# A change to a kernel

A Trainium2 kernel in raw Bass. Each change is traced through the code before it is run; then its result is given, and at the end why.

## The inputs

The reference program's inputs, by name, type and shape:

~~~text
x: float32 [64, 256, 256]
ctx_768: float32 [64, 120, 192]
L0_xattn_Wq: float32 [256, 256]
L0_xattn_Wk: float32 [192, 256]
L0_xattn_Wv: float32 [192, 256]
L0_xattn_Wo: float32 [256, 256]
L0_xattn_bo: float32 [256]
L0_ffn_ln1_g: float32 [256]
L0_ffn_ln1_b: float32 [256]
L0_ffn_w1: float32 [1024, 256]
L0_ffn_b1: float32 [1024]
L0_ffn_ln2_g: float32 [1024]
L0_ffn_ln2_b: float32 [1024]
L0_ffn_w2: float32 [256, 1024]
L0_ffn_b2: float32 [256]
~~~

## The kernel

This version passes the check below. Parts that the changes do not touch are left out, as marked.

~~~python
from contextlib import ExitStack
import numpy as np
import concourse.bass as bass
from concourse import mybir
P = 128
ALU = mybir.AluOpType
ACT = mybir.ActivationFunctionType
AX = mybir.AxisListType
F32 = mybir.dt.float32
F16 = mybir.dt.float16
BF16 = mybir.dt.bfloat16
HEADS = 8
LN_EPS = 1e-5
QMAX = 127.0
CLIP = 1e-5
MAGIC = 12582912.0
HALF_ONE = 1536.0
SUM_SCALE = 1.0 / 64.0
MAGIC_H = MAGIC + float(0x6600)
def live(b, n):
    return not isinstance(b, int) or 0 <= b < n
def after(eng, sem, count):
    if not (isinstance(count, int) and count <= 0):
        eng.wait_ge(sem, count)
def steps(eng, first, last, skew_first, skew_last, body, unroll=2, aside={}):
    skew_last -= (skew_last - skew_first) % unroll
    for i in range(first, skew_first):
        body(i, i % unroll)
        if i in aside:
            aside[i]()
    with eng.Fori(skew_first, skew_last - unroll + 1, unroll) as i:
        for n in range(unroll):
            body(i + n, n)
    for i in range(skew_last, last):
        body(i, i % unroll)
        if i in aside:
            aside[i]()
def xattn_ffn(nc, x, x_t, ctx_t_in, wq, wk, wv, wo, bo, ln1_g, ln1_b, w1, b1, ln2_g, ln2_b, w2, b2, out):
    NB, ROWS, D = x.shape
    KV = ctx_t_in.shape[3]
    F = w1.shape[2]
    T = ROWS // P
    C = D // P
    FC = F // P
    HD = D // HEADS
# ... lines 46 to 51 left out
    with ExitStack() as ctx:
        def sb(name, shape, dt=F32, scope=ctx):
            return scope.enter_context(nc.sbuf_tensor(name, shape, dt))
        def sem(name):
            return ctx.enter_context(nc.semaphore(name))
        banks = ctx.enter_context(nc.psum_tensor("banks", [P, 8, 512], F32))
        bank = [banks[:, n, :] for n in range(4)]
        pair_a = banks[:, 4:6, :]
        pair_b = banks[:, 6:8, :]
        ident_h = sb("ident_h", [P, P], F16)
# ... lines 62 to 65 left out
        spread = sb("spread", [P, C * T, HC, 32], F16)
# ... lines 67 to 70 left out
        head_sel = sb("head_sel", [P, T * C, KV], F16)
        wq_c = sb("wq_c", [P, C, D])
        wo_sb = sb("wo_sb", [P, C, D])
        w_kv = sb("w_kv", [P, 3, D])
        bo_bc = sb("bo_bc", [P, D])
        neg_half = sb("neg_half", [P, 2 * T])
        w1_t = sb("w1_t", [P, C, F], BF16)
# ... lines 78 to 83 stand in the diff
        b2_bc = sb("b2_bc", [P, D])
        eps_t = sb("eps_t", [P, T])
        inv_d3 = sb("inv_d3", [P, T])
        hq = sb("hq", [P, 4, T, D], BF16)
        h_t = sb("h_t", [P, NB, T * C, P], BF16)
        h_dq = sb("h_dq", [P, NB, T])
# ... lines 90 to 99 left out
        b2_done = sem("b2_done")
        s_const = sem("s_const")
# ... lines 102 to 176 left out
        nm_part = sb("nm_part", [P, 2, HC, 32], F16)
        nm_t = sb("nm_t", [P, 2, P], F16)
        inv_sum = sb("inv_sum", [P, 2, P])
        inv_hi = sb("inv_hi", [P, 2, P], F16)
        inv_part = sb("inv_part", [P, 2, P], F16)
        o_t = sb("o_t", [P, 2, C, ROWS])
        xr = sb("xr", [P, 4, T, D])
        h = sb("h", [P, 4, T, D])
# ... lines 185 to 191 left out
        w2_sum = sb("w2_sum", [P, D], BF16)
        neg_one = sb("neg_one", [P, P], F16)
# ... lines 194 to 197 left out
        g_r = sb("g_r", [P, 2, T])
        g_max = sb("g_max", [P, 4, T])
        g_inv = sb("g_inv", [P, 2, T])
        g_qs = sb("g_qs", [P, 2, T])
        g_dq = sb("g_dq", [P, 4, T])
# ... lines 203 to 220 left out
        gr_done = sem("gr_done")
        g_centred = sem("g_centred")
        g_affine = sem("g_affine")
# ... lines 224 to 226 left out
        gqs_done = sem("gqs_done")
        gdq_done = sem("gdq_done")
        gq_done = sem("gq_done")
        gt_ps = sem("gt_ps")
        gt_done = sem("gt_done")
# ... lines 232 to 237 stand in the diff
        x_in = sb("x_in", [P, 2, T, D], scope=early_mem)
        xt = sb("xt", [P, 2, C, ROWS], scope=early_mem)
        x_sq = sb("x_sq", [P, 2, T, D], BF16, scope=early_mem)
        r_bc = sb("r_bc", [P, 2, ROWS], scope=early_mem)
        ctx_t = sb("ctx_t", [P, 2, 2, KV], scope=early_mem)
        w1_raw = sb("w1_raw", [P, C, F], scope=early_mem)
        w2_raw = sb("w2_raw", [P, FC, D], scope=early_mem)
        b1_row = sb("b1_row", [1, F], scope=early_mem)
        b1_part = sb("b1_part", [1, 3, F], BF16, scope=early_mem)
        wq_sb = sb("wq_sb", [P, C, D], scope=early_mem)
        early_mem.close()
        ffn_mem = ctx.enter_context(ExitStack())
        g2_bc = sb("g2_bc", [P, F], scope=ffn_mem)
        b2n_bc = sb("b2n_bc", [P, F], scope=ffn_mem)
        bias_st = sb("bias_st", [P, 2, P], BF16, scope=ffn_mem)
        g = sb("g", [P, 2, T, F], scope=ffn_mem)
        gn_low = sb("gn_low", [P, 2, T, F + 4], scope=ffn_mem)
        late_mem = ExitStack()
        probs = sb("probs", [KV, 2, HC, C, ROWS], scope=late_mem)
        q_t = sb("q_t", [P, 2, C, ROWS], scope=late_mem)
        k_t = sb("k_t", [P, 2, C, KV], scope=late_mem)
        v_sb = sb("v_sb", [KV, 4, D], scope=late_mem)
        o_raw = sb("o_raw", [P, 2, C, ROWS], scope=late_mem)
# ... lines 261 to 267 stand in the diff
        gn = [a[:, :, 0:F] for a in gn_rows]
        gn_floor = [a[:, :, F:F + 1] for a in gn_rows]
        gn_floored = [a[:, :, 0:F + 1] for a in gn_rows]
# ... lines 271 to 283 stand in the diff
            return min(b, NB) if isinstance(b, int) else b
        with nc.Block() as block:
            @block.sync
            def _(sp):
                def load_rows():
                    for dst, src in ((g1_bc, ln1_g), (b1n_bc, ln1_b), (b2_bc, b2)):
                        sp.dma_start(dst[:, :], src.rearrange("(a n) -> a n", a=1).to_broadcast([P, D])).then_inc(rows_load, 16)
                def load_bias():
                    sp.dma_start(b1_row[:, :], b1.rearrange("(a n) -> a n", a=1)).then_inc(b1_load, 16)
                def load_weight(n):
                    part = slice(n % 4 * F * C // 4, (n % 4 + 1) * F * C // 4)
                    raw, src = ((w1_raw, w1), (w2_raw, w2))[n // 4]
                    sp.dma_start(raw[:, :, :].rearrange("p a n -> p (a n)")[:, part],
                                 src.rearrange("p a n -> p (a n)")[:, part]).then_inc(w_load, 16)
                def store_bias():
                    sp.wait_ge(s_b1, 4)
                    for row, parts in ((0, 3), (3, 2), (5, 1)):
                        sp.dma_start(b1_rows[row:row + parts].rearrange("(a r) n -> a (r n)", a=1),
                                     b1_part[0:1, 0:parts, :].rearrange("a r n -> a (r n)")).then_inc(bias_stored, 16)
                def place_bias():
                    sp.wait_ge(bias_stored, 16 * 3)
                    for k in range(HC):
                        sp.dma_start(bias_mov[32 * k:32 * k + NBIAS, :], b1_rows[:, :]).then_inc(bias_load, 16)
                def load_last():
                    sp.dma_start(wo_sb[:, :, :], wo.rearrange("(c p) n -> p c n", p=P)).then_inc(s_load, 16)
                    sp.dma_start(bo_bc[:, :], bo.rearrange("(a n) -> a n", a=1).to_broadcast([P, D])).then_inc(s_load, 16)
                def load_gains():
                    sp.wait_ge(x_ssq, NB * T)
                    for dst, src in ((g2_bc, ln2_g), (b2n_bc, ln2_b)):
                        sp.wait_ge(kvq_ps, NB)
                        sp.dma_start(dst[:, :], src.rearrange("(a n) -> a n", a=1).to_broadcast([P, F])).then_inc(gains_loaded, 16)
                aside = {-3: load_last, 0: load_rows, W_STEP - 1: load_bias, W_STEP + 9: store_bias, W_STEP + 10: place_bias, NB - 1: load_gains}
                aside.update({W_STEP + n: (lambda n=n: load_weight(n)) for n in range(8)})
                def store_r(b, q):
                    sp.wait_ge(r_done, b + 1)
                    sp.dma_start(r_rows[b].rearrange("(p t) -> p t", t=T), x_r[:, q, :]).then_inc(r_stored[q], 16)
                def turn_rows(b, r):
                    sp.wait_ge(hq_cast, b + 1)
                    sp.dma_start(h_t[:, b, :, :], hq[:, r, :, :].rearrange("p t n -> p (t n)"), transpose=True).then_inc(turned[r], 16)
                def attn(i, n):
# ... lines 324 to 328 left out
                    if live(b, NB):
                        after(sp, q_done, b - 1)
                        sp.dma_start(ctx_t[:, q, :, :], ctx_t_in[b]).then_inc(ctx_loaded[q], 16)
                        after(sp, h_centred, b - 5)
                        sp.dma_start(xt[:, q, :, :], x_t[b]).then_inc(xt_loaded[q], 16)
                    b = i + 5
                    if live(b, NB):
                        after(sp, x_ssq, (b - 1) * T)
                        sp.dma_start(x_in[:, q, :, :], x[b].rearrange("(t p) n -> p t n", p=P)).then_inc(x_loaded[q], 16)
# ... lines 338 to 344 left out
                    if live(b, NB):
                        after(sp, x1_stored[r], (b - r) * 4)
                        sp.dma_start(xr[:, r, :, :], x[b].rearrange("(t p) n -> p t n", p=P)).then_inc(xr_loaded[r], 16)
                    b, r = i - 3, (n + 1) % 4
                    if live(b, NB):
                        sp.wait_ge(b2_done, b + 1)
                        sp.dma_start(out[b].rearrange("(t p) n -> p t n", p=P), xr[:, r, :, :]).then_inc(x1_stored[r], 16)
                    b = i + 3
                    if live(b, NB):
                        sp.wait_ge(r_stored[q], (b - q) * 8 + 16)
                        sp.dma_start(r_bc[:, q, :], r_rows[b].rearrange("(a n) -> a n", a=1).to_broadcast([P, ROWS])).then_inc(r_loaded[q], 16)
                steps(sp, A0, NB + 5, L0, L1, attn, 4, aside)
# ... lines 357 to 362 stand in the diff
                    pool.memset(m[:, :], 0.0).then_inc(s_id, 1)
                    pool.wait_ge(s_id, 2 * n + 1)
                    pool.affine_select(out=m[:, :], in_=m[:, :], compare_op=ALU.not_equal, fill=1.0,
                                       base=0, pattern=[[-1, P]], channel_multiplier=1).then_inc(s_id, 1)
                for m, value in ((neg_half, -0.5), (eps_t, LN_EPS), (inv_d3, 1.0 / D ** 3)):
                    pool.memset(m[:, :], value).then_inc(s_const, 1)
                pool.memset(bias_row[:, :, :, :], 0.0).then_inc(s_const, 1)
# ... lines 370 to 382 left out
                pool.wait_ge(s_const, N_CONST)
                def bias_here():
                    pool.wait_ge(s_load, 16 * 2)
                def round_weight(m):
                    raw = (w1_raw, w2_raw)[m]
                    pool.wait_ge(mean_done, 2)
                    pool.tensor_scalar(raw[:, :, :], raw[:, :, :], w_inv[:, m:m + 1], MAGIC, ALU.mult, ALU.add).then_inc(w_rounded, 1)
                def split_scales(m):
# ... lines 391 to 394 left out
                    pool.tensor_copy(bias_row[:, v, :, 0:3], h_inv[:, v, :].unsqueeze(3).to_broadcast([P, n, T, 3])).then_inc(split_chain, 1)
# ... lines 396 to 398 left out
                    pool.tensor_copy(bias_row[:, v, :, 3:5], h_res[:, v, :].unsqueeze(3).to_broadcast([P, n, T, 2])).then_inc(split_chain, 1)
# ... lines 400 to 405 left out
                def add_bo(b, r):
                    pool.wait_ge(xr_loaded[r], (b - r) * 4 + 16)
                    pool.tensor_tensor(xr[:, r, :, :], xr[:, r, :, :], bo_bc[:, :].unsqueeze(1).to_broadcast([P, T, D]),
                                       ALU.add).then_inc(xr_done, 1)
                def add_b2(b, r):
                    pool.wait_ge(h_centred, b + 1)
                    pool.tensor_tensor(xr[:, r, :, :], xr[:, r, :, :], b2_bc[:, :].unsqueeze(1).to_broadcast([P, T, D]),
                                       ALU.add).then_inc(b2_done, 1)
                def quantise(b, r):
# ... lines 415 to 417 left out
                    for t in range(T):
                        last = pool.tensor_scalar(h[:, r, t, :], h[:, r, t, :], h_qs[:, q, t:t + 1], MAGIC,
                                                  ALU.mult, ALU.add)
                    last.then_inc(hq_done, 1)
                def attn(i, n):
                    p, q = n % 2, 1 - n % 2
                    b = i + 3
                    if live(b, NB):
                        pool.wait_ge(x_ssq, b * T + T)
                        pool.tensor_tensor(x_var[:, q, :], x_dev[:, q, :], inv_d3[:, :], ALU.mult).then_inc(r_chain, 1)
                        pool.wait_ge(r_chain, b * 2 + 1)
                        pool.tensor_tensor(x_ve[:, q, :], x_var[:, q, :], eps_t[:, :], ALU.add).then_inc(r_chain, 1)
# ... lines 430 to 438 left out
                    b = i - 2
                    if live(b, NB):
                        after(pool, h_affine, b - 1)
                        pool.wait_ge(f_ve_done, b + 1)
                        pool.tensor_tensor(f_r[:, p, :], f_ve[:, p, :], neg_half[:, 0:T], ALU.pow).then_inc(f_r_done, 1)
# ... lines 444 to 449 stand in the diff
                    b = j - 1
                    if live(b, NB):
                        if live(j, NB):
                            pool.wait_ge(g_affine, j * T + T)
# ... lines 454 to 464 stand in the diff
                        pool.wait_ge(gve_done, b + 1)
# ... lines 466 to 474 stand in the diff
                    pool.tensor_tensor(f_r[:, m % 2, :], f_ve[:, m % 2, :], neg_half[:, 0:T], ALU.pow).then_inc(f_r_done, 1)
                steps(pool, A0, NB, L0, L1, attn, 4, aside)
                add_bo(NB - 1, 3)
                add_b2(NB - 3, 1)
                ffn(-1, 3)
                power(NB - 2, 2)
                ffn(0, 0)
                quantise(NB - 3, 1)
                add_b2(NB - 2, 2)
                ffn(1, 1)
                power(NB - 1, 3)
                quantise(NB - 2, 2)
                add_b2(NB - 1, 3)
                ffn(2, 2)
                quantise(NB - 1, 3)
# ... lines 490 to 502 stand in the diff
                for c in range(C * T):
                    dve.memset(sum_sel[:, c, SR * c:SR * (c + 1)], SUM_SCALE).then_inc(s_const, 1)
                dve.wait_ge(wq_sum, 1)
                dve.wait_ge(wq_load, 16)
                for c in range(C):
                    dve.scalar_tensor_tensor(out=wq_c[:, c, :], in0=bank[1][:, 0:D], scalar=-1.0 / D, in1=wq_sb[:, c, :],
                                             op0=ALU.mult, op1=ALU.add).then_inc(wq_centred, 1)
                dve.wait_ge(s_map, 5)
                dve.tensor_reduce(head_row[:, :], head_map[:, :, :], AX.X, ALU.add).then_inc(s_head, 1)
                dve.tensor_reduce(part_sign[:, :], part_sel[:, :], AX.X, ALU.add).then_inc(s_head, 1)
                dve.wait_ge(s_head, 2)
                dve.tensor_copy(head_sel[:, :, :], head_row[:, :].unsqueeze(2).to_broadcast([P, T * C, KV])).then_inc(s_head, 1)
                def rows_here():
                    dve.wait_ge(rows_load, 16 * 3)
                def magnitude(n):
# ... lines 518 to 520 left out
                    dve.tensor_reduce(w_abs[:, part, m:m + 1], w[:, part * C * F // 2:(part + 1) * C * F // 2], AX.X, ALU.add,
                                      apply_absolute_value=True).then_inc(mag_done, 1)
                def mean_magnitude():
                    dve.wait_ge(mag_sum, 1)
                    dve.tensor_scalar(w_mean[:, :], bank[2][:, 0:2], 1.0 / (F * D), CLIP, ALU.mult, ALU.max).then_inc(mean_done, 1)
                    dve.wait_ge(mean_done, 1)
                    dve.reciprocal(w_inv[:, :], w_mean[:, :]).then_inc(mean_done, 1)
                    dve.tensor_scalar(w_out[:, :], w_mean[:, 1:2], 1.0 / QMAX, None, ALU.mult).then_inc(w_out_done, 1)
# ... lines 529 to 542 left out
                def invert_scales(n):
                    v = slice(SPLIT[n], SPLIT[n + 1])
                    dve.wait_ge(hq_done, SPLIT[n + 1])
                    dve.tensor_scalar(h_dq[:, v, :], h_dq[:, v, :], w_mean[:, 0:1], None, ALU.mult).then_inc(scale_done, 1)
                    dve.wait_ge(scale_done, n + 1)
                    dve.reciprocal(h_inv[:, v, :], h_dq[:, v, :]).then_inc(scale_inv, 1)
                def split_last():
# ... lines 550 to 552 left out
                    dve.tensor_copy(bias_row[:, v, :, 0:3], h_inv[:, v, :].unsqueeze(3).to_broadcast([P, n, T, 3])).then_inc(last_split, 1)
# ... lines 554 to 556 left out
                    dve.tensor_copy(bias_row[:, v, :, 3:5], h_res[:, v, :].unsqueeze(3).to_broadcast([P, n, T, 2])).then_inc(last_split, 1)
# ... lines 558 to 566 left out
                def attn(i, n):
                    p, q = n % 2, 1 - n % 2
                    r1, r2 = (n + 1) % 4, (n + 2) % 4
                    b = i - 2
                    if live(b, NB):
                        dve.wait_ge(xr_done, b + 1)
                        dve.wait_ge(y_ps, b + 1)
                        dve.tensor_tensor(xr[:, r2, :, :], y_p, xr[:, r2, :, :], ALU.add).then_inc(x1_done, 1)
                    b = i + 1
                    if live(b, NB):
                        after(dve, nmt_ps, b - 1)
                        dve.wait_ge(max_ps, b + 1)
                        dve.tensor_reduce(nm_part[:, q, :, 0:T * C], s_p, AX.X, ALU.max, negate=True).then_inc(max_done, 1)
                    b = i - 1
                    if live(b, NB):
                        after(dve, split_done, b - 1)
                        dve.wait_ge(sum_ps, b + 1)
                        dve.reciprocal(inv_sum[:, q, :], sum_p).then_inc(inv_done, 1)
# ... lines 585 to 591 left out
                    if live(b, NB):
                        after(dve, spread_ps, b - 1)
                        dve.wait_ge(hi_done, b + 1)
                        dve.scalar_tensor_tensor(out=inv_part[:, q, :], in0=inv_hi[:, q, :], scalar=part_sign[:, 0:1],
                                                 in1=inv_sum[:, q, :], op0=ALU.mult, op1=ALU.add).then_inc(split_done, 1)
                    b = i - 3
                    if live(b, NB):
# ... lines 599 to 602 left out
                        for t in range(T):
                            last = dve.scalar_tensor_tensor(out=h[:, r1, t, :], in0=h[:, r1, t, :],
# ... lines 605 to 615 left out
                    if live(b, NB):
# ... lines 617 to 619 left out
                        dve.tensor_tensor(o_t[:, q, :, :], spread_p, o_raw[:, q, :, :], ALU.mult).then_inc(on_done, 1)
                    b = i - 2
                    if live(b, NB):
                        dve.wait_ge(x1_aggr, b + 1)
                        dve.tensor_scalar(f_ve[:, p, :], f_mv[:, p, :, 1], 1.0 + LN_EPS, LN_EPS * LN_EPS,
                                          ALU.mult, ALU.add).then_inc(f_ve_done, 1)
                    b = i - 3
                    if live(b, NB):
                        dve.wait_ge(h_affine, b + 1)
                        dve.tensor_reduce(h_max[:, q, :], h[:, r1, :, :], AX.X, ALU.max,
                                          apply_absolute_value=True).then_inc(h_maxed, 1)
                    b = i - 2
                    if live(b, NB):
                        after(dve, hq_cast, b - 3)
                        for t in range(T):
                            last = dve.scalar_tensor_tensor(out=h[:, r2, t, :], in0=xr[:, r2, t, :],
                                                            scalar=f_mv[:, p, t, 0:1], in1=g1_bc[:, :],
                                                            op0=ALU.subtract, op1=ALU.mult)
                            if t == 0 and live(i - 3, NB):
                                after(dve, hq_done, i - 4)
                                dve.wait_ge(h_maxed, i - 2)
                                dve.tensor_scalar(h_cl[:, q, :], h_max[:, q, :], CLIP, 1.0 / QMAX,
                                                  ALU.max, ALU.mult).then_inc(h_clipped, 1)
                        last.then_inc(h_centred, 1)
                    b = i - 3
                    if live(b, NB):
                        if not live(i - 2, NB):
                            dve.wait_ge(h_maxed, b + 1)
                            dve.tensor_scalar(h_cl[:, q, :], h_max[:, q, :], CLIP, 1.0 / QMAX,
                                              ALU.max, ALU.mult).then_inc(h_clipped, 1)
                        dve.wait_ge(h_clipped, b + 1)
                        dve.reciprocal(h_qs[:, q, :], h_cl[:, q, :]).then_inc(h_scaled, 1)
                    b = i + 2
                    if live(b, NB):
# ... lines 654 to 656 left out
                        dve.tensor_tensor(q_t[:, p, :, :].rearrange("p m (t n) -> p m t n", t=T),
                                          q_p.rearrange("p m (t n) -> p m t n", t=T),
                                          r_bc[:, p, :].rearrange("p (n t) -> p t n", t=T).unsqueeze(1).to_broadcast([P, C, T, P]),
                                          ALU.mult).then_inc(q_done, 1)
                def centre(j, n):
                    p = n % 2
                    dve.wait_ge(gnm_done, j + 1)
                    after(dve, gt_ps, (j - 3) * T)
                    for t in range(T):
                        dve.scalar_tensor_tensor(out=gn[n][:, t, :], in0=g[:, p, t, :], scalar=g_nm[:, p, t:t + 1],
                                                 in1=g2_bc[:, :], op0=ALU.add, op1=ALU.mult).then_inc(g_centred, 1)
                    if isinstance(j, int) and j < 4:
                        dve.memset(gn_floor[n], CLIP).then_inc(floor_set, 1)
                def ffn(j, n, centred=False):
# ... lines 671 to 673 left out
                    dve.wait_ge(gr_done, j + 1)
                    for t in range(T):
                        dve.wait_ge(g_centred, j * T + t + 1)
                        dve.scalar_tensor_tensor(out=gn[n][:, t, :], in0=gn[n][:, t, :], scalar=g_r[:, p, t:t + 1],
                                                 in1=b2n_bc[:, :], op0=ALU.mult, op1=ALU.add).then_inc(g_affine, 1)
# ... lines 679 to 681 left out
                    dve.wait_ge(g_affine, j * T + T)
                    dve.tensor_reduce(g_max[:, n, :], gn_floored[n], AX.X, ALU.max,
                                      apply_absolute_value=True).then_inc(g_maxed, 1)
                    after(dve, gqs_done, j - 1)
                    dve.wait_ge(g_maxed, j + 1)
                    dve.reciprocal(g_inv[:, p, :], g_max[:, n, :]).then_inc(g_inverted, 1)
                def add_y(b, r):
                    dve.wait_ge(xr_done, b + 1)
                    dve.wait_ge(y_ps, b + 1)
                    dve.tensor_tensor(xr[:, r, :, :], y_p, xr[:, r, :, :], ALU.add).then_inc(x1_done, 1)
                def invert(b, r):
# ... lines 693 to 695 left out
                    dve.reciprocal(inv_sum[:, p, :], sum_p).then_inc(inv_done, 1)
                def split(b, r):
# ... lines 698 to 700 left out
                    dve.scalar_tensor_tensor(out=inv_part[:, p, :], in0=inv_hi[:, p, :], scalar=part_sign[:, 0:1],
                                             in1=inv_sum[:, p, :], op0=ALU.mult, op1=ALU.add).then_inc(split_done, 1)
                def weigh(b, r):
# ... lines 704 to 707 left out
                    dve.tensor_tensor(o_t[:, p, :, :], spread_p, o_raw[:, p, :, :], ALU.mult).then_inc(on_done, 1)
                def statistics(b, r):
# ... lines 710 to 719 left out
                    dve.tensor_scalar(f_ve[:, p, :], f_mv[:, p, :, 1], 1.0 + LN_EPS, LN_EPS * LN_EPS,
                                      ALU.mult, ALU.add).then_inc(f_ve_done, 1)
                def centre_h(b, r):
                    p = r % 2
                    dve.wait_ge(hq_cast, b - 3)
                    for t in range(T):
                        last = dve.scalar_tensor_tensor(out=h[:, r, t, :], in0=xr[:, r, t, :],
                                                        scalar=f_mv[:, p, t, 0:1], in1=g1_bc[:, :],
                                                        op0=ALU.subtract, op1=ALU.mult)
                    last.then_inc(h_centred, 1)
                def affine_h(b, r):
# ... lines 731 to 733 left out
                    for t in range(T):
                        last = dve.scalar_tensor_tensor(out=h[:, r, t, :], in0=h[:, r, t, :],
                                                        scalar=f_r[:, p, t:t + 1], in1=b1n_bc[:, :],
                                                        op0=ALU.mult, op1=ALU.add)
                    last.then_inc(h_affine, 1)
                    dve.wait_ge(h_affine, b + 1)
                    dve.tensor_reduce(h_max[:, p, :], h[:, r, :, :], AX.X, ALU.max,
                                      apply_absolute_value=True).then_inc(h_maxed, 1)
                    dve.wait_ge(hq_done, b - 1)
                    dve.wait_ge(h_maxed, b + 1)
                    dve.tensor_scalar(h_cl[:, p, :], h_max[:, p, :], CLIP, 1.0 / QMAX,
                                      ALU.max, ALU.mult).then_inc(h_clipped, 1)
                    dve.wait_ge(h_clipped, b + 1)
                    dve.reciprocal(h_qs[:, p, :], h_cl[:, p, :]).then_inc(h_scaled, 1)
                steps(dve, A0, NB - 1, L0, L1, attn, 4, aside)
# ... lines 749 to 756 left out
                centre(0, 0)
                add_y(NB - 2, 2)
                ffn(0, 0, True)
# ... lines 760 to 764 left out
                centre(1, 1)
                weigh(NB - 1, 3)
                ffn(1, 1, True)
                add_y(NB - 1, 3)
                statistics(NB - 1, 3)
                affine_h(NB - 2, 2)
                centre_h(NB - 1, 3)
                ffn(2, 2)
                affine_h(NB - 1, 3)
# ... lines 774 to 780 stand in the diff
                act.dma_start(w_kv[:, 0, :], wk[0:P, :]).then_inc(kv_load, 16)
                act.dma_start(w_kv[:, 1, :], wv[0:P, :]).then_inc(kv_load, 16)
                act.dma_start(w_kv[0:HALF, 2, :], wk[P:P + HALF, :]).then_inc(kv_load, 16)
                act.dma_start(w_kv[HALF:P, 2, :], wv[P:P + HALF, :]).then_inc(kv_load, 16)
                def place_weight(n):
                    m, part = n // 2, n % 2
                    raw, wt = ((w1_raw, w1_t), (w2_raw, w2_t))[m]
                    cols = slice(part * C * F // 2, (part + 1) * C * F // 2)
                    act.wait_ge(w_clamped, n + 1)
                    act.activation(wt[:, :, :].rearrange("p a n -> p (a n)")[:, cols],
                                   raw[:, :, :].rearrange("p a n -> p (a n)")[:, cols], ACT.Copy, bias=-MAGIC).then_inc(tern_done, 1)
                aside = {W_STEP + 15 + n: (lambda n=n: place_weight(n)) for n in range(4)}
                def cast_rows(b, r):
                    act.wait_ge(hq_done, b + 1)
                    after(act, turned[r], (b - r) * 4)
                    act.activation(hq[:, r, :, :], h[:, r, :, :], ACT.Copy, bias=-MAGIC).then_inc(hq_cast, 1)
                def copy_o(b, p):
                    after(act, on_done, b - 1)
                    act.wait_ge(o_ps, b + 1)
                    act.activation(o_raw[:, p, :, :], o_p, ACT.Copy).then_inc(o_done, 1)
                def high_half(b, p):
                    after(act, split_done, b - 1)
                    act.wait_ge(inv_done, b + 1)
                    act.activation(inv_hi[:, p, :], inv_sum[:, p, :], ACT.Copy).then_inc(hi_done, 1)
# ... lines 805 to 809 left out
                def copy_minima(b, p):
                    after(act, sc_ps, b - 1)
                    act.wait_ge(nmt_ps, b + 1)
                    act.activation(nm_t[:, p, :], nmt_p, ACT.Copy).then_inc(nmt_done, 1)
                def attn(i, n):
# ... lines 815 to 819 left out
                    if live(b, NB):
                        after(act, r_chain, 2 * b - 3)
                        act.wait_ge(x_loaded[p], (b - p) * 8 + 16)
                        for t in range(T):
                            act.activation(x_sq[:, p, t, :], x_in[:, p, t, :], ACT.Copy,
                                           accum_out=x_sum[:, p, t:t + 1]).then_inc(x_summed, 1)
                        for t in range(T):
                            act.wait_ge(x_summed, b * T + t + 1)
                            act.activation(x_sq[:, p, t, :], x_in[:, p, t, :], ACT.Square, scale=-float(D),
# ... lines 829 to 840 left out
                    if live(b, NB):
                        act.wait_ge(kvq_ps, b + 1)
                        act.wait_ge(q_done, b + 1)
                        act.activation(k_t[:, p, :, :], k_p, ACT.Copy).then_inc(k_done, 1)
                        after(act, o_ps, b - 3)
                        act.activation(v_sb[:, r, :], v_p, ACT.Copy).then_inc(v_done, 1)
# ... lines 847 to 854 left out
                def deviations(b, p):
                    deviation(b, 0, p)
                    act.wait_ge(gelu_done, b * T + T)
                    act.activation(g_nm[:, p, :], g_sum[:, p, :], ACT.Copy, scale=-1.0 / F).then_inc(gnm_done, 1)
# ... lines 859 to 861 left out
                    act.activation(g_ve[:, p, :], g_ssq[:, p, :], ACT.Copy, scale=1.0 / F ** 3, bias=LN_EPS).then_inc(gve_done, 1)
                def bias_turned(b, p):
                    act.wait_ge(bt_ps, b + 2)
                    after(act, u_ps, (b - 2) * T)
                    act.activation(bias_st[:, p, :], biast_p, ACT.Copy).then_inc(bt_done, 2)
                def quant_scale(b, r):
# ... lines 868 to 870 left out
                    act.activation(g_qs[:, p, :], g_inv[:, p, :], ACT.Copy, scale=QMAX).then_inc(gqs_done, 1)
                def gelus_turned(b):
                    for t in range(T):
                        act.wait_ge(gt_ps, b * T + t + 1)
                        after(act, y2_ps, b)
                        act.activation(g_t_words[:, t, :], gt_words[:, t, :], ACT.Copy).then_inc(gt_done, 1)
                def residual(b, t, r):
                    act.wait_ge(y2_ps, b + 1)
                    act.wait_ge(gdq_done, b + 1)
                    if t == 0:
                        after(act, stored[r], (b - r) * 4)
                    act.activation(res[:, r, t, :], y2_p[:, t, :], ACT.Copy, scale=g_dq[:, r, t:t + 1]).then_inc(out_done, 1)
                def ffn(j, n):
                    q = 1 - n % 2
                    b = j + 1
                    if live(b, NB):
                        after(act, g_centred, j * T)
# ... lines 888 to 894 left out
                    if live(b, NB):
                        for t in range(T):
                            residual(b, t, (n + 1) % 4)
# ... lines 898 to 901 left out
                    if live(b, NB):
                        gelus_turned(b)
                steps(act, A0, NB - 2, L0, L1, attn, 4, aside)
# ... lines 905 to 920 left out
                act.activation(w2_sum[:, :], y2_p[:, 0, :], ACT.Copy).then_inc(w2_summed, 1)
# ... lines 922 to 927 left out
                act.wait_ge(g_centred, T)
                for t in range(T):
                    gelu(2, t, 0)
                deviations(2, 0)
                cast_rows(NB - 3, 1)
                quant_scale(0, 0)
                bias_turned(4, 0)
                ffn(2, 2)
# ... lines 936 to 942 stand in the diff
                def strip(j):
                    return slice(32 * j, 32 * j + 32)
                pe.wait_ge(s_const, N_CONST)
                pe.wait_ge(wq_load, 16)
                for c in range(C):
                    last = pe.matmul(bank[1][:, 0:D], ones[:, :], wq_sb[:, c, :], start=(c == 0), stop=(c == C - 1))
# ... lines 949 to 957 left out
                def sum_magnitudes():
# ... lines 959 to 961 left out
                    for n in range(2):
                        last = pe.matmul(bank[2][:, 0:2], ones[:, :], w_abs[:, n, :], start=(n == 0), stop=(n == 1))
                    last.then_inc(mag_sum, 1)
                    pe.wait_ge(mean_done, 1)
                def sum_weights():
# ... lines 967 to 969 left out
                    for f in range(FC):
                        last = pe.matmul(y2_p[:, 0, :], ident_b[:, :], w2_t[:, f, :], start=(f == 0), stop=(f == FC - 1))
                    last.then_inc(w2s_ps, 1)
                aside = {-1: row_maps, 0: last_loads, W_STEP + 12: sum_magnitudes}
                def rows_up(b, n):
# ... lines 975 to 977 left out
                    for t in range(T):
                        after(pe, gelu_done, (b - 1) * T + t + 1)
                        for m in range(F // 512):
                            cols = slice(m * 512, (m + 1) * 512)
                            for c in range(C):
                                pe.matmul(u_p[t][:, cols], h_t[:, b, t * C + c, :], w1_t[:, c, cols],
                                          start=(c == 0), stop=False, skip_group_check=True)
                    for m in range(F // 512):
                        for t in range(T):
                            k = 32 * (T * (n % 2) + t)
                            cols = slice(m * 512, (m + 1) * 512)
                            last = pe.matmul(u_p[t][:, cols], bias_st[k:k + NBIAS, n // 2, :],
                                             bias_mov[k:k + NBIAS, cols], start=False, stop=True, skip_group_check=True)
                    last.then_inc(u_ps, T)
                def turn_bias(b):
# ... lines 993 to 998 stand in the diff
                    if live(b, NB):
                        if isinstance(b, int) and b == 0:
# ... lines 1001 to 1011 stand in the diff
                    b = j + 3
                    if n % 2 == 1 and live(b, NB):
                        turn_bias(b)
                    b = j - 2
                    if live(b, NB):
                        after(pe, out_done, b * T)
# ... lines 1018 to 1027 stand in the diff
                    after(pe, probs_done, 4 * (b - 1))
                    pe.wait_ge(q_done, b + 1)
                    pe.wait_ge(k_done, b + 1)
                    for t in range(T):
                        for c in range(C):
                            for j in range(HC):
# ... lines 1034 to 1036 left out
                def values(b, r):
# ... lines 1038 to 1040 left out
                    for c in range(C):
                        for j in range(HC):
                            h_ = HC * c + j
                            last = pe.matmul(o_p[strip(j), c, :], v_sb[:, r, h_ * HD:(h_ + 1) * HD],
                                             probs[:, r % 2, j, c, :], start=True, stop=True, skip_group_check=True)
                    last.then_inc(o_ps, 1)
                def sums(b, p):
                    after(pe, x1_done, b)
                    for c in range(C):
                        for t in range(T):
                            for j in range(HC):
                                last = pe.matmul(sum_p[strip(j), :], sum_sel[0:KV, c * T + t, :],
                                                 probs[:, p, j, c, t * P:(t + 1) * P],
                                                 start=(c == 0 and t == 0), stop=(c == C - 1 and t == T - 1),
                                                 skip_group_check=True)
                    last.then_inc(sum_ps, 1)
                def keys_values(b, p):
# ... lines 1058 to 1060 left out
                    for m in range(C):
                        pe.matmul(k_p[:, m, :], w_kv[:, 0, m * P:(m + 1) * P], ctx_t[:, p, 0, :],
                                  start=(m == 0), stop=False, skip_group_check=True)
                    pe.matmul(v_p, ctx_t[:, p, 0, :], w_kv[:, 1, :], start=True, stop=False)
                    pe.matmul(k_p[:, 0, :], w_kv[low, 2, 0:P], ctx_t[low, p, 1, :],
                              start=False, stop=False, skip_group_check=True)
                    pe.matmul(v_p, ctx_t[high, p, 1, :], w_kv[high, 2, :], start=False, stop=True)
                    pe.matmul(k_p[:, 1, :], w_kv[low, 2, P:D], ctx_t[low, p, 1, :],
                              start=False, stop=True, skip_group_check=True)
                def scores(b, p):
                    after(pe, max_done, left(b + 2))
                    pe.wait_ge(nmt_done, b + 1)
                    for c in range(C):
                        for j in range(HC):
                            pe.matmul(sc_p[:, j, c, :], k_t[strip(j), p, c, :], q_t[strip(j), p, c, :],
                                      start=(c == 0), stop=False, skip_group_check=True)
                    for c in range(C):
                        for t in range(T):
                            for j in range(HC):
                                last = pe.matmul(sc_p[:, j, c, t * P:(t + 1) * P], head_sel[strip(j), t * C + c, :],
                                                 nm_t[strip(j), p, :], start=False, stop=(c == C - 1 and t == T - 1),
                                                 skip_group_check=True)
# ... lines 1083 to 1098 left out
                def turn_minima(b, p):
                    after(pe, o_done, b - 1)
                    pe.wait_ge(max_done, b + 1)
                    pe.transpose(nmt_p, nm_part[:, p, :, :].rearrange("p j n -> p (j n)"), ident_h[:, :]).then_inc(nmt_ps, 1)
# ... lines 1103 to 1128 left out
                steps(pe, A0, NB - 2, L0, L1, attn, 4, aside)
# ... lines 1130 to 1155 left out
                spread_inverses(NB - 1, 1)
                project(NB - 1, 1)
                ffn(1, 1)
                ffn(2, 2)
                ffn(3, 3)
# ... lines 1161 to 1167 stand in the diff
def laid_out(inputs):
    a = {name: np.asarray(v) for name, v in inputs.items()}
    nb, rows, d = a["x"].shape
    a["x_t"] = a["x"].transpose(0, 2, 1).reshape(nb, d // P, P, rows).transpose(0, 2, 1, 3)
    turned = a["ctx_768"].transpose(0, 2, 1)
    rest = turned[:, P:, :]
    a["ctx_t"] = np.stack([turned[:, :P, :], np.concatenate([rest, rest], axis=1)], axis=2)
    for name, w in (("w1_t", a["L0_ffn_w1"]), ("w2_t", a["L0_ffn_w2"])):
# ... lines 1176 to 1192 left out
~~~

## The check

Each version is built for the chip and then run in the instruction-level simulator with its race detector on. The run must end, and the outputs must be finite and agree with the reference within bounds. A version can fail by a data race, a semaphore race, a deadlock, NaN or inf, wrong values, a read of memory that it has not written, or a refusal by the build. The simulator fills memory that was never written with NaN and refuses most reads of bytes that still belong to an earlier tile.

## Change 1, to the kernel above

~~~diff
--- before.py
+++ after.py
@@ -78,6 +78,7 @@
         w2_t = sb("w2_t", [P, FC, D], BF16)
         w_mean = sb("w_mean", [P, 2])
         w_out = sb("w_out", [P, 1])
+        top = sb("top", [P, 1])
         bias_mov = sb("bias_mov", [P, F], BF16)
         g1_bc = sb("g1_bc", [P, D])
         b1n_bc = sb("b1n_bc", [P, D])
@@ -232,6 +233,13 @@
         y2_ps = sem("y2_ps")
         out_done = sem("out_done")
         stored = [sem(f"stored{r}") for r in range(4)]
+        last_max = sem("last_max")
+        last_inv = sem("last_inv")
+        last_qs = sem("last_qs")
+        last_quant = sem("last_quant")
+        last_y = sem("last_y")
+        last_out = sem("last_out")
+        last_stored = sem("last_stored")
         w_abs = sb("w_abs", [P, 2, 2])
         w_inv = sb("w_inv", [P, 2])
         early_mem = ExitStack()
@@ -261,7 +269,7 @@
         late_mem.close()
         res = sb("res", [P, 4, T, D], scope=ffn_mem)
         g_t = sb("g_t", [P, T, FC, P], F16, scope=ffn_mem)
-        late_pad = sb("late_pad", [P, 1024], scope=ffn_mem)
+        g_t_last = sb("g_t_last", [P, T, FC, P], F16, scope=ffn_mem)
         g_dev = sb("g_dev", [P, T, F], BF16, scope=ffn_mem)
         gn_high = sb("gn_high", [P, 2, T, F + 4], scope=ffn_mem)
         gn_rows = [gn_low[:, 0, :, :], gn_low[:, 1, :, :], gn_high[:, 0, :, :], gn_high[:, 1, :, :]]
@@ -271,13 +279,15 @@
         gn_half = [a.bitcast(F16) for a in gn_rows]
         gt_p = banks[:, 0:T, :].bitcast(F16).rearrange("p t (f n) -> p t f n", n=P)
         gt_words = banks[:, 0:T, :]
+        y2_last = bank[3].rearrange("p (t n) -> p t n", t=T)
+        g_t_last_words = g_t_last[:, :, :, :].rearrange("p t f n -> p t (f n)").bitcast(F32)
         g_t_words = g_t[:, :, :, :].rearrange("p t f n -> p t (f n)").bitcast(F32)
         y2_p = bank[2].rearrange("p (t n) -> p t n", t=T)
         biast_p = bank[3][:, 512 - P:512]
         u_p = [pair_a.rearrange("p a n -> p (a n)"), pair_b.rearrange("p a n -> p (a n)")]
         A0, L0, L1 = -5, 24, NB - 5
         FFN_L0, FFN_L1, FFN_END = 8, NB - 3, NB + 3
-        N_CONST = 6 + C * T
+        N_CONST = 7 + C * T
         SPLIT = (0, (NB - 12) // 2, NB - 12, NB)
         W_STEP = 4
         def left(b):
@@ -357,6 +367,13 @@
                 for r in range(4):
                     sp.wait_ge(x1_stored[r], NB * 4)
                 sp.wait_ge(bias_load, 16 * HC)
+                def store_last(b, t, count):
+                    sp.wait_ge(last_out, count)
+                    sp.dma_start(out[b].rearrange("(t p) n -> p t n", p=P)[:, t, :], res[:, b % 4, t, :]).then_inc(last_stored, 16)
+                for n, b in enumerate((NB - 2, NB - 1)):
+                    for t in range(T):
+                        store_last(b, t, n * T + t + 1)
+                sp.wait_ge(last_stored, 16 * 2 * T)
             @block.gpsimd
             def _(pool):
                 for n, m in enumerate((ident_h, ident_b)):
@@ -444,6 +461,17 @@
                     b = i - 3
                     if live(b, NB):
                         quantise(b, (n + 1) % 4)
+                def store(b, r):
+                    pool.wait_ge(out_done, b * T + T)
+                    pool.dma_start(out[b].rearrange("(t p) n -> p t n", p=P), res[:, r, :, :],
+                                   accum_op=ALU.add).then_inc(stored[r], 16)
+                def out_scale(b, r):
+                    pool.tensor_tensor(g_dq[:, r, :], g_max[:, r, :], w_out[:, 0:1].to_broadcast([P, T]),
+                                       ALU.mult).then_inc(gdq_done, 1)
+                def quantise_rows(t, r):
+                    p = r % 2
+                    pool.tensor_scalar(gn[r][:, t, :], gn[r][:, t, :], g_qs[:, p, t:t + 1], MAGIC_H,
+                                       ALU.mult, ALU.add).then_inc(gq_done, 1)
                 def ffn(j, n):
                     p, q = n % 2, 1 - n % 2
                     r3 = (n + 3) % 4
@@ -454,11 +482,9 @@
                         pool.wait_ge(gqs_done, b + 1)
                         if isinstance(j, int) and j == 1:
                             pool.wait_ge(w_out_done, 1)
-                        pool.tensor_tensor(g_dq[:, r3, :], g_max[:, r3, :], w_out[:, 0:1].to_broadcast([P, T]),
-                                           ALU.mult).then_inc(gdq_done, 1)
-                        for t in range(T):
-                            pool.tensor_scalar(gn[r3][:, t, :], gn[r3][:, t, :], g_qs[:, q, t:t + 1], MAGIC_H,
-                                               ALU.mult, ALU.add).then_inc(gq_done, 1)
+                        out_scale(b, r3)
+                        for t in range(T):
+                            quantise_rows(t, r3)
                     b = j + 1
                     if live(b, NB):
                         after(pool, g_affine, j * T)
@@ -466,9 +492,7 @@
                         pool.tensor_tensor(g_r[:, q, :], g_ve[:, q, :], neg_half[:, 0:T], ALU.pow).then_inc(gr_done, 1)
                     b, r = j - 4, n
                     if live(b, NB):
-                        pool.wait_ge(out_done, b * T + T)
-                        pool.dma_start(out[b].rearrange("(t p) n -> p t n", p=P), res[:, r, :, :],
-                                       accum_op=ALU.add).then_inc(stored[r], 16)
+                        store(b, r)
                 def power(b, m):
                     pool.wait_ge(h_affine, b - 1)
                     pool.wait_ge(f_ve_done, b + 1)
@@ -490,13 +514,26 @@
                 for r in range(4):
                     pool.wait_ge(x1_stored[r], NB * 4)
                 ffn(3, 3)
-                steps(pool, 4, FFN_END + 1, FFN_L0, FFN_L1, ffn, 4)
+                steps(pool, 4, NB - 1, FFN_L0, FFN_L1, ffn, 4)
+                pool.wait_ge(g_affine, NB * T)
+                pool.wait_ge(gqs_done, NB - 1)
+                out_scale(NB - 2, 2)
+                for t in range(T):
+                    quantise_rows(t, 2)
+                pool.wait_ge(last_qs, 1)
+                quantise_rows(0, 3)
+                store(NB - 5, 3)
+                pool.wait_ge(last_max, T)
+                out_scale(NB - 1, 3)
+                store(NB - 4, 0)
+                store(NB - 3, 1)
                 for r in range(4):
-                    pool.wait_ge(stored[r], NB * 4)
+                    pool.wait_ge(stored[r], NB * 4 if r < 2 else NB * 4 - 16)
             @block.vector
             def _(dve):
                 dve.memset(ones[:, :], 1.0).then_inc(s_const, 1)
                 dve.memset(neg_one[:, :], -HALF_ONE).then_inc(s_const, 1)
+                dve.memset(top[:, :], QMAX).then_inc(s_const, 1)
                 dve.memset(sum_sel[:, :, :], 0.0).then_inc(s_sel, 1)
                 dve.memset(nm_part[:, :, :, :], 0.0).then_inc(s_sel, 1)
                 dve.wait_ge(s_sel, 2)
@@ -774,7 +811,39 @@
                 ffn(3, 3)
                 invert_scales(2)
                 split_last()
-                steps(dve, 4, NB, FFN_L0, FFN_L1, ffn, 4)
+                steps(dve, 4, NB - 1, FFN_L0, FFN_L1, ffn, 4)
+                centre(NB - 1, 3)
+                dve.wait_ge(gr_done, NB)
+                for t in range(T):
+                    dve.wait_ge(g_centred, (NB - 1) * T + t + 1)
+                    dve.scalar_tensor_tensor(out=gn[3][:, t, :], in0=gn[3][:, t, :], scalar=g_r[:, 1, t:t + 1],
+                                             in1=b2n_bc[:, :], op0=ALU.mult, op1=ALU.add).then_inc(g_affine, 1)
+                dve.wait_ge(gdq_done, NB - 4)
+                dve.wait_ge(gqs_done, NB - 2)
+                dve.wait_ge(gq_done, (NB - 2) * T)
+                for t in range(T):
+                    dve.wait_ge(g_affine, (NB - 1) * T + t + 1)
+                    dve.tensor_reduce(g_max[:, 3, t:t + 1], gn_floored[3][:, t, :], AX.X, ALU.max,
+                                      apply_absolute_value=True).then_inc(last_max, 1)
+                    dve.wait_ge(last_max, t + 1)
+                    dve.reciprocal(g_inv[:, 1, t:t + 1], g_max[:, 3, t:t + 1]).then_inc(last_inv, 1)
+                    dve.wait_ge(last_inv, t + 1)
+                    dve.tensor_tensor(g_qs[:, 1, t:t + 1], g_inv[:, 1, t:t + 1], top[:, :], ALU.mult).then_inc(last_qs, 1)
+                dve.wait_ge(last_qs, T)
+                dve.tensor_scalar(gn[3][:, 1, :], gn[3][:, 1, :], g_qs[:, 1, 1:2], MAGIC_H, ALU.mult, ALU.add).then_inc(last_quant, 1)
+                def add_residual(b, t, r, y):
+                    dve.scalar_tensor_tensor(out=res[:, r, t, :], in0=y[:, t, :], scalar=g_dq[:, r, t:t + 1],
+                                             in1=xr[:, r, t, :], op0=ALU.mult, op1=ALU.add).then_inc(last_out, 1)
+                dve.wait_ge(b2_done, NB)
+                dve.wait_ge(stored[2], (NB - 4) * 4)
+                dve.wait_ge(y2_ps, NB - 1)
+                dve.wait_ge(gdq_done, NB)
+                for t in range(T):
+                    add_residual(NB - 2, t, 2, y2_p)
+                dve.wait_ge(stored[3], (NB - 4) * 4)
+                for t in range(T):
+                    dve.wait_ge(last_y, t + 1)
+                    add_residual(NB - 1, t, 3, y2_last)
             @block.scalar
             def _(act):
                 act.dma_start(wq_sb[:, :, :], wq.rearrange("(c p) n -> p c n", p=P)).then_inc(wq_load, 16)
@@ -936,7 +1005,13 @@
                 cast_rows(NB - 2, 2)
                 ffn(3, 3)
                 cast_rows(NB - 1, 3)
-                steps(act, 4, FFN_END, FFN_L0, FFN_L1, ffn, 4)
+                steps(act, 4, NB, FFN_L0, FFN_L1, ffn, 4)
+                for t in range(T):
+                    residual(NB - 3, t, 1)
+                gelus_turned(NB - 2)
+                for t in range(T):
+                    act.wait_ge(gt_ps, (NB - 1) * T + t + 1)
+                    act.activation(g_t_last_words[:, t, :], gt_words[:, t, :], ACT.Copy).then_inc(gt_done, 1)
             @block.tensor
             def _(pe):
                 low, high = slice(0, HALF), slice(HALF, P)
@@ -993,6 +1068,16 @@
                     after(pe, bt_done, b)
                     pe.matmul(biast_p, bias_row[:, bass.ds(b, 2), :, :].rearrange("p b t n -> p (b t n)"), ident_b[:, :],
                               start=True, stop=True).then_inc(bt_ps, 2)
+                def turn_gelus(b, t, r):
+                    after(pe, gt_done, (b - 1) * T + t + 1)
+                    for f in range(FC):
+                        last = pe.transpose(gt_p[:, t, f, :], gn_half[r][:, t, 2 * f * P:2 * (f + 1) * P:2], ident_h[:, :])
+                    last.then_inc(gt_ps, 1)
+                def rows_down(b, t, y, turned_rows):
+                    pe.wait_ge(gt_done, b * T + t + 1)
+                    for f in range(FC):
+                        pe.matmul(y[:, t, :], turned_rows[:, t, f, :], w2_t[:, f, :],
+                                  start=(t == 0 and f == 0), stop=False, skip_group_check=True)
                 def ffn(j, n):
                     r2 = (n + 2) % 4
                     b = j - 2
@@ -1001,11 +1086,7 @@
                             pe.wait_ge(x1_done, NB)
                         for t in range(T):
                             pe.wait_ge(gq_done, b * T + t + 1)
-                            after(pe, gt_done, (b - 1) * T + t + 1)
-                            for f in range(FC):
-                                last = pe.transpose(gt_p[:, t, f, :],
-                                                    gn_half[r2][:, t, 2 * f * P:2 * (f + 1) * P:2], ident_h[:, :])
-                            last.then_inc(gt_ps, 1)
+                            turn_gelus(b, t, r2)
                     b = j + 2
                     if live(b, NB):
                         rows_up(b, r2)
@@ -1018,10 +1099,7 @@
                         if isinstance(b, int) and b == 0:
                             pe.wait_ge(w2_summed, 1)
                         for t in range(T):
-                            pe.wait_ge(gt_done, b * T + t + 1)
-                            for f in range(FC):
-                                pe.matmul(y2_p[:, t, :], g_t[:, t, f, :], w2_t[:, f, :],
-                                          start=(t == 0 and f == 0), stop=False, skip_group_check=True)
+                            rows_down(b, t, y2_p, g_t)
                         pe.matmul(y2_p, neg_one[:, :], w2_sum[:, :].unsqueeze(1).to_broadcast([P, T, D]),
                                   start=False, stop=True, skip_group_check=True).then_inc(y2_ps, 1)
                 def maxima(b, p):
@@ -1161,7 +1239,24 @@
                 for r in range(4):
                     pe.wait_ge(turned[r], NB * 4)
                 pe.wait_ge(last_split, 5)
-                steps(pe, 4, FFN_END, FFN_L0, FFN_L1, ffn, 4)
+                steps(pe, 4, NB, FFN_L0, FFN_L1, ffn, 4)
+                pe.wait_ge(gq_done, (NB - 2) * T + 1)
+                turn_gelus(NB - 2, 0, 2)
+                pe.wait_ge(out_done, (NB - 2) * T)
+                rows_down(NB - 2, 0, y2_p, g_t)
+                pe.wait_ge(gq_done, (NB - 2) * T + 2)
+                turn_gelus(NB - 2, 1, 2)
+                pe.wait_ge(gq_done, (NB - 1) * T + 1)
+                turn_gelus(NB - 1, 0, 3)
+                rows_down(NB - 2, 1, y2_p, g_t)
+                pe.matmul(y2_p, neg_one[:, :], w2_sum[:, :].unsqueeze(1).to_broadcast([P, T, D]),
+                          start=False, stop=True, skip_group_check=True).then_inc(y2_ps, 1)
+                rows_down(NB - 1, 0, y2_last, g_t_last)
+                pe.matmul(y2_last[:, 0, :], neg_one[:, :], w2_sum[:, :], start=False, stop=True, skip_group_check=True).then_inc(last_y, 1)
+                pe.wait_ge(last_quant, 1)
+                turn_gelus(NB - 1, 1, 3)
+                rows_down(NB - 1, 1, y2_last, g_t_last)
+                pe.matmul(y2_last[:, 1, :], neg_one[:, :], w2_sum[:, :], start=False, stop=True, skip_group_check=True).then_inc(last_y, 1)
 INS = ["x", "x_t", "ctx_t", "L0_xattn_Wq", "L0_xattn_Wk", "L0_xattn_Wv", "L0_xattn_Wo", "L0_xattn_bo",
        "L0_ffn_ln1_g", "L0_ffn_ln1_b", "w1_t", "L0_ffn_b1", "L0_ffn_ln2_g", "L0_ffn_ln2_b",
        "w2_t", "L0_ffn_b2"]
~~~

### Trace

1. Hunks in order.
- `top` [P,1] added.
- Seven semaphores added, `last_max` to `last_stored`.
- `late_pad` is replaced by `g_t_last`, F16.
- `y2_last` = `bank[3]` and `g_t_last_words` added; `N_CONST` becomes 7 + C*T.
- SP: four stores from `res` to `out[NB-2]` and `out[NB-1]`.
- Pool: `store`, `out_scale` and `quantise_rows` become helpers. The loop ends at NB-2 and a written tail follows. The final `stored` counts change for r = 2, 3.
- DVE: memset of `top`. The loop ends at NB-2. The tail has per-row maxima, scales, one quantisation and the residual adds.
- ACT: loop to NB-1, then residual(NB-3), `gelus_turned(NB-2)` and copies to `g_t_last`.
- PE: helpers `turn_gelus` and `rows_down`; loop to NB-1; tail with `y2_p` (bank 2) and `y2_last` (bank 3).

2. Sizes. `y2_p` splits 512 columns into T rows of D. `gt_p` needs FC*128 halves in a 1024-half bank. With T=2 (the tail names rows 0 and 1), D=256, FC=8, F=1024. `g_t_last` is 2*8*128*2 = 4096 bytes and `late_pad` was 1024*4 = 4096, so that swap is neutral. `top` adds 4 bytes before any padding. No total can be formed, and the growth is small.

3. Constants. DVE adds one `s_const` increment for `top` and `N_CONST` rises by one. Is `top` ordered before its DVE read? PE waits for `N_CONST` before the matmuls on `bank[1]`, and DVE then executes `dve.wait_ge(wq_sum, 1)`. The memset is therefore ordered before the later `tensor_tensor`. Closed.

4. Loop ends. The residues n = 2 and 3 for NB-2 and NB-1 imply NB divisible by 4. Pool's last looped j is NB-2: it scales b = NB-3, makes `g_r` for NB-1 in slot q = 1, and stores NB-6. The tail covers NB-2 with r=2, then stores NB-5, NB-4, NB-3 with r = 3, 0, 1. `stored[0]` and `stored[1]` reach NB*4; `stored[2]` and `stored[3]` have one batch fewer, NB*4-16. These match the final waits.

5. DVE tail. `centre(NB-1, 3)` waits for `gt_ps` at (NB-4)*T, so the transposes of NB-5 from `gn[3]` are over. `gr_done` NB is supplied by step 4's `g_r`. Reuse of `g_max[:,3]` needs the NB-5 scale: `gdq_done` NB-4. `g_inv[:,1]` was last read for NB-3: `gqs_done` NB-2. `g_qs[:,1]` was last read by Pool for NB-3: `gq_done` (NB-2)*T. Each intermediate reduce, reciprocal and multiply is waited through `last_max`, `last_inv`, `last_qs`. All closed.

6. Can Pool overwrite row 0 of `gn[3]` while DVE reduces it? `pool.wait_ge(last_qs, 1)` follows the row-0 reduce through the chain; the second reduce reads row 1 only. Row 1 is quantised by DVE after `last_qs` T. MAGIC_H gives the same low half-words on either engine. `out_scale(NB-1, 3)` waits for `last_max` T, and `g_dq[:,3]` is free because `store(NB-5, 3)` already waited for `out_done`. Closed.

7. ACT and PE progress. `gq_done` reaches (NB-1)*T after NB-2 and (NB-1)*T+1 after row 0 of NB-1; PE waits for exactly those values. ACT does residual(NB-3), which PE's `out_done` (NB-2)*T needs before bank 2 is restarted. `gelus_turned(NB-2)` waits for `y2_ps` NB-2, given at PE's j = NB-1. `turn_gelus(NB-1, 0, 3)` waits for `gt_done` (NB-2)*T+1, so bank 0 has been copied. The final row waits for (NB-2)*T+2, so bank 1 has been copied. `g_t_last` is separate from `g_t`, so ACT need not wait for bank 2's matmuls. No cycle appears.

8. Final stores. `res[:,2]` and `res[:,3]` were last read by the stores of NB-6 and NB-5: (NB-4)*4 in each semaphore, which DVE waits for. `b2_done` NB covers both `xr` reads. SP first waits for every `x1_stored`, so the plain stores land after the first writes of `out`, and `res` now includes `xr`. `last_stored` is awaited only at its full 64. Closed.

9. Accumulation in bank 3. Row 0's first matmul has start=True and clears the bank's bits on all quadrants. Row 1 begins with start=False on columns 256 to 511, whose bits are clear, so it overwrites and then accumulates. The -1536 correction is added per row. The values are right. The earlier user of the bank, `biast_p`, has its last reader in ACT's `bias_turned`; the waits opening `rows_up` are left out, but NB-1's bias comes from that copy and many stages separate it.

10. Is bank 3 idle when DVE reads it? PE emits, after row 0:
`pe.matmul(y2_last[:, 0, :], ...).then_inc(last_y, 1)`, then waits for `last_quant` 1, transposes row 1 into bank 1, and runs `rows_down(NB - 1, 1, y2_last, g_t_last)`.
DVE runs `dve.wait_ge(last_y, t + 1)` with t = 0, then `add_residual(NB - 1, 0, 3, y2_last)`, reading columns 0 to 255 of bank 3. The PE matmuls write columns 256 to 511 of the same bank, all 128 partitions.

11. Test for an order. `last_quant` is incremented by DVE before any residual add, so it does not put the read before the write. `rows_down` waits for `gt_done` NB*T, which comes from ACT; ACT waits only for `gt_ps`. PE has no wait on `last_out`, and DVE waits for `last_y` 1, not 2, before the first read. Nothing orders the read against row 1's matmuls. DVE may also be held back by `stored[3]` while PE proceeds.

12. The Trainium skill (PSUM page) says a TensorE write and a VectorE read in one bank and quadrant collide even at disjoint columns, and that guards must go by bank and quadrant. Bank 2's residuals comply: DVE reads `y2_p` after `y2_ps` NB-1, when both rows are finished, and PE never writes bank 2 again. `gt_p` gives each t its own bank. Only `y2_last` puts two separately released rows in one bank.

13. Weighing. Counts, slots, lifetimes and arithmetic close. The one open place is bank 3: DVE reading row 0 of NB-1 while PE may accumulate row 1. Whether the two overlap in time depends on latencies, but no semaphore separates them, so a detector that works by order and bank would report it. If only byte overlap or actual simultaneity counts, the version could pass. The forecast is a PSUM bank conflict, a data race.

Verdict before the run: it fails with a data race (chance of passing: 36 in 100).

### Result

The version failed with a data race.

~~~text
PsumBankConflict: PSUM bank conflict (core 0): PE WRITE(banks) and the earlier DVE READ(banks) both use PSUM bank 3, partitions 0-31, and nothing orders them: the earlier instruction is DVE instruction #1588 and engine PE is only synchronized with DVE instructions through #1585.
Prior Instruction I-3760 : DVE TensorScalarPtr wait:S[last_y]>=1 out=[dt.float32@res_set+1536:[[2048, 128], [1, 256]]] in=[dt.float32@banks_set+1536:[[4096, 128], [1, 256]], dt.float32@g_dq_set+6:[[8, 128], [1, 1]], dt.float32@xr_set+1536:[[2048, 128], [1, 256]]] op0=AluOpType.mult reverse0=False op1=AluOpType.add reverse1=False apply_transpose=False is_tensor_scalar_addr=False is_scalar_tensor_tensor=True is_tensor_tensor_scan=False negate_second_output=False  update:S[last_out]++1
Current Instruction I-10262 :  PE Matmult wait:S[gt_done]>=128 out=[dt.float32@banks_set+1792:[[4096, 128], [1, 256]]] in=[dt.bfloat16@w2_t_set:[[2048, 128], [1, 256]], dt.float16@g_t_last_set+1024:[[2048, 128], [1, 128]]] start_tensor_calc=False stop_tensor_calc=False tile_size=(128, 128) tile_position=(0, 0) 
~~~

## Trying a fix

Steps 10 to 12 found it: DVE #1588 reads `banks_set+1536`, row 0; PE's matmul writes `banks_set+1792`, row 1, same bank 3, synchronized only through #1585. PE must wait for that read's `last_out`, T + 1, before row 1; delaying DVE instead would give up the row-by-row release.

~~~diff
--- before.py
+++ after.py
@@ -1256,4 +1256,5 @@
                 pe.wait_ge(last_quant, 1)
                 turn_gelus(NB - 1, 1, 3)
+                pe.wait_ge(last_out, T + 1)
                 rows_down(NB - 1, 1, y2_last, g_t_last)
                 pe.matmul(y2_last[:, 1, :], neg_one[:, :], w2_sum[:, :], start=False, stop=True, skip_group_check=True).then_inc(last_y, 1)
~~~

The third `last_out` increment completes DVE's read of row 0, so row 1's matmuls now follow it. DVE reaches that add through `last_y` 1, `b2_done` NB, `y2_ps` NB-1, `gdq_done` NB and two `stored` counts, none of which needs row 1's matmuls, so no cycle is added. All `last_out` increments come from DVE in order. Space and counts stay unchanged. The remaining risk is a second fault in the tail that this one hid. Chance of passing: 87 in 100.

The patched version passed the check.

The passing run confirms that the wait on `last_out` closes the bank conflict without a deadlock; the patched version was not run on a chip. It cures the fault. PE's row-1 matmuls give up any overlap with DVE's row-0 add, and thereby also wait for its `stored[3]` count. "PE must wait" is too strong: a bank of its own for row 1 would also do. The separate release of row 0 stays.

## Why change 1 failed

The rule is on the Trainium skill's PSUM page: engines are to be ordered by bank and 32-partition quadrant, whichever columns they touch. That page measured TensorE-write against VectorE-read collisions at disjoint columns, with status 1004 and wrong data, so a run on the chip can go wrong if the two overlap in time. The kernel before the change, on the printed lines, handed over bank 2 with both rows finished, by `y2_ps`, and restarted it after `out_done`.

The trace in hindsight. The forecast was right, and steps 10 to 12 decided it.

Step 3 rests partly on the left-out PE lines that increment `wq_sum`. Step 9's "many stages separate it" for `biast_p` names no order, but the printed lines give one. `rows_down(NB - 1, 0, y2_last, g_t_last)` waits for `gt_done` (NB-1)*T+1, which ACT reaches in its tail, after every `bias_turned` in its program order.

The result settles step 13's doubt: for these two engines in PSUM, the detector works by bank, partitions and order, not by byte overlap. The trace named no second fault, and the patched version passed with that one order added.

To carry over. When a change hands out parts of one PSUM bank by separate semaphore counts, check that the producer's later writes to the same bank and 32-partition quadrants are ordered against the consumer's read of the earlier part, even at disjoint columns, or put the parts in different banks or quadrants.
